# A change to a kernel

A Trainium2 kernel in raw Bass. Each change is traced through the code before it is run; then its result is given, and at the end why.

## The inputs

From the reference program:

~~~python
kernel_name = 'mk_xattn_ffn_d1_seqx_r2_0e7031'
~~~

The reference program's inputs, by name, type and shape:

~~~text
x: float32 [16, 256, 512]
ctx_1024: float32 [16, 256, 512]
L0_xattn_wq: float32 [512, 512]
L0_xattn_wk: float32 [512, 512]
L0_xattn_wv: float32 [512, 512]
L0_xattn_wo_w: float32 [512, 512]
L0_xattn_wo_b: float32 [512]
L0_ffn_W_in: float32 [512, 2048]
L0_ffn_b_in: float32 [2048]
L0_ffn_W_out: float32 [2048, 512]
L0_ffn_b_out: float32 [512]
~~~

## The kernel

This version passes the check below. Parts that the changes do not touch are left out, as marked.

~~~python
from contextlib import ExitStack
import numpy as np
import concourse.bass as bass
from concourse import mybir
ACT = mybir.ActivationFunctionType
ALU = mybir.AluOpType
AX_X = mybir.AxisListType.X
F32 = mybir.dt.float32
F32R = mybir.dt.float32r
BF16 = mybir.dt.bfloat16
F16 = mybir.dt.float16
I32 = mybir.dt.int32
ABSMAX = bass.bass_isa.ReduceOp.absmax
P = 128
NB, S, D = 16, 256, 512
H, DK = 16, 32
FF = 2048
TOK = NB * S
KC = D // P
NC4 = H // KC
WINDOW = 128
STACK = P // DK
MROW = 3 * DK
VW = DK + 1
GW = NC4 * VW
FC = FF // P
# ... lines 27 to 30 left out
SPILT = NT - KEPT
# ... lines 32 to 41 left out
def constants():
    half = D // 2
# ... lines 44 to 55 left out
def build(nc, t):
# ... lines 57 to 66 left out
    with ExitStack() as ctx:
# ... lines 68 to 72 left out
        ident = sb("ident", [P, P])
# ... lines 74 to 83 left out
        w_hi, w_lo = {}, {}
# ... lines 85 to 91 left out
        q_st = sb("q_st", [P, H, S], F32R, pa)
        k_st = sb("k_st", [P, H, S], F32R, pa)
        stage = sb("stage", [P, 2, KC, S], F32, pa)
        part_hi = {n: sb(n + "_hi", [P, KC, S], F32R, pa) for n in ("q", "k")}
        part_lo = {n: sb(n + "_lo", [P, KC, S], F32R, pa) for n in ("q", "k")}
        v_sb = sb("v_sb", [P, 2, 2, H, VW], F32, pa)
        probs = sb("probs", [P, 4, 2, S], F32, pa)
        t_hi = sb("t_hi", [P, KC, S], F32R, pa)
        t_lo = sb("t_lo", [P, KC, S], F32R, pa)
        ctx_raw = sb("ctx_raw", [P, KC, S], F32, pa)
        cT_hi = sb("cT_hi", [P, KC, S], F32R, pa)
        cT_lo = sb("cT_lo", [P, KC, S], F32R, pa)
# ... lines 104 to 106 left out
        x_res = sb("x_res", [P, 2, D], F32, pa)
        rt = sb("rt", [P, 2, 2, S], F32, pa)
        roped = sb("roped", [P, KC, S], F32, pa)
# ... lines 110 to 112 left out
        neg_max = sb("neg_max", [P, 2, P], F32, pa)
# ... lines 114 to 146 left out
        bank = [ctx.enter_context(nc.psum_tensor(f"bank{i}", [P, 512], F32)) for i in range(8)]
        ring = bank[0:2]
        kv_bank = bank[2:4]
        q_bank = bank[4:6]
        pv_bank = bank[6:8]
        c_in, ident_in, b_out_in = sem("c_in"), sem("ident_in"), sem("b_out_in")
        w_in = {n: sem("in_" + n) for n in ("wk", "wq", "wv", "wo")}
        w_hi_done, w_lo_done, const_done, sel_done = sem("w_hi_done"), sem("w_lo_done"), sem("const_done"), sem("sel_done")
# ... lines 155 to 159 left out
        ot_mm, ot_hi, ot_lo = sem("ot_mm"), sem("ot_hi"), sem("ot_lo")
        c_hi, c_lo = sem("c_hi"), sem("c_lo")
        v_mm, o_mm, v_done = sem("v_mm"), sem("o_mm"), sem("v_done")
        qk_mm = {n: sem(n + "_mm") for n in ("q", "k")}
        rope_step = {n: sem(f"rope_{n}_step") for n in ("q", "k")}
        hi_done = {n: sem(n + "_hi_done") for n in ("q", "k")}
        lo_done = {n: sem(n + "_lo_done") for n in ("q", "k")}
        stage_in = {n: sem(n + "_stage_in") for n in ("q", "k")}
        stacked = {n: sem(n + "_stacked") for n in ("q", "k")}
        s_mm, max_done, msplit, mT_mm, mT_done = (sem(n) for n in ("s_mm", "max_done", "msplit", "mT_mm", "mT_done"))
        st_mm, exp_done, p_ready, pv_mm = sem("st_mm"), sem("exp_done"), sem("p_ready"), sem("pv_mm")
        rec_done, onorm = sem("rec_done"), sem("onorm")
        xres_b, res_done = sem("xres_b"), sem("res_done")
        wq_chain, wq_round, wt_mm, wt_done = sem("wq_chain"), sem("wq_round"), sem("wt_mm"), sem("wt_done")
# ... lines 174 to 189 left out
        ROPE_OPS = 6
# ... lines 191 to 193 left out
        STAGED = 16 * (STACK - 1)
        SLOT = {"k": 0, "q": 1}
        ORDER = [NC4 * c + i for i in range(NC4) for c in range(KC)]
# ... lines 197 to 204 left out
        def wait(e, s, value):
            if isinstance(value, int) and value <= 0:
                return
            e.wait_ge(s, value)
        def chain(e, s, base, separate=False):
            n = [0]
            def link(ins):
# ... lines 212 to 214 left out
                if separate:
                    apart(e)
            link.count = n
            return link
        def rsqrt_seed(dve, link, v, r):
            link(dve.tensor_scalar(r.bitcast(I32), v.bitcast(I32), 1, None, ALU.logical_shift_right))
            link(dve.tensor_scalar(r.bitcast(I32), r.bitcast(I32), -1.0, RSQRT_SEED, ALU.mult, ALU.add))
        def rsqrt(e, link, v, r, tmp):
            for _ in range(3):
                link(e.tensor_tensor(tmp, r, r, ALU.mult))
                link(e.tensor_tensor(tmp, tmp, v, ALU.mult))
                link(e.tensor_scalar(tmp, tmp, -0.5, 1.5, ALU.mult, ALU.add))
                link(e.tensor_tensor(r, r, tmp, ALU.mult))
        def apart(e):
            e.sem_inc(passed, 1)
        v_flat = v_sb[:].rearrange("p a b h e -> p (a b h e)")[:, 0:KC * D]
        weight_stage = {"wk": v_flat.rearrange("p (c e) -> p c e", c=KC),
                        "wq": probs[:].rearrange("p a k q -> p a (k q)"),
                        "wv": stage[:].rearrange("p n (c a) t -> p (n c) (a t)", c=2),
                        "wo": probs[:].rearrange("p a k q -> p a (k q)")}
        block = ctx.enter_context(nc.Block())
# ... lines 236 to 243 stand in the diff
                sp.dma_start(x_ln[:], x_rows[bass.ds(j, 1)].rearrange("o p s d -> p (o s) d")).then_inc(xln_in, 16)
            def load_xres(j):
                wait(sp, x1_out, 16 * j)
                apart(sp)
                wait(sp, y2_done, 2 * j)
                sp.dma_start(x_res[:], x_rows[bass.ds(j, 1)].rearrange("o p s d -> p (o s) d")).then_inc(xres_in, 16)
            def store_x1(j):
                sp.wait_ge(res_done, 2 * j + 2)
                sp.dma_start(x1_rows[bass.ds(j, 1)].rearrange("o p s d -> p (o s) d"), x_res[:]).then_inc(x1_out, 16)
# ... lines 253 to 267 stand in the diff
            load_ctx(0)
            for n in ("wk", "wq", "wv"):
                sp.dma_start(weight_stage[n], wsrc[n]).then_inc(w_in[n], 16)
# ... lines 271 to 275 left out
            load_xln(1)
            load_ctx(1)
            load_win(0)
# ... lines 279 to 303 stand in the diff
                step(2 * i, True, True, True, True)
                step(2 * i + 1, True, True, True, True)
            for b in range(NB - 4, NB):
# ... lines 307 to 358 left out
        def _(pe):
            def split3(out, lhs, rhs, first, last):
                (l_hi, l_lo), (r_hi, r_lo) = lhs, rhs
                pe.matmul(out, l_hi, r_hi, start=first, stop=False)
                pe.matmul(out, l_hi, r_lo, start=False, stop=False)
                return pe.matmul(out, l_lo, r_hi, start=False, stop=last)
# ... lines 365 to 371 stand in the diff
            def o_transposes(j, s):
                if s == 0:
                    pe.wait_ge(onorm, NC4 * (j + 1))
                for c in range(KC):
                    mm = pe.transpose(pv_bank[s][:, c * P:(c + 1) * P], o_n[:, s, c].rearrange("p i d -> p (i d)"), ident[:])
                mm.then_inc(ot_mm, 1)
            def v_tile(j, s):
                pe.wait_ge(rope_step["k"], ROPE_OPS * (j + 1))
                for c in range(KC):
                    tok = slice(s * P, (s + 1) * P)
                    mm = split3(kv_bank[s][:], (cT_hi[:, c, tok], cT_lo[:, c, tok]),
                                (w_hi["wv"][:, c], w_lo["wv"][:, c]), c == 0, c == KC - 1)
# ... lines 384 to 395 stand in the diff
                dst = (kv_bank if which == "k" else q_bank)[half]
                w = "w" + which
                for a in range(2):
                    e = slice((2 * half + a) * P, (2 * half + a + 1) * P)
                    for c in range(KC):
# ... lines 401 to 416 stand in the diff
                        pe.wait_ge(stacked[name], NC4 * b + n // KC + 1)
                if n < 2:
                    wait(pe, exp_done, H * b)
                else:
                    pe.wait_ge(max_done, 2 * (H * b + n - 1))
                for qb in range(2):
# ... lines 423 to 434 stand in the diff
                    pe.wait_ge(mT_done, NC4 * b + n // KC + 1)
                if n < 2:
                    pe.wait_ge(max_done, 2 * H * (b + 1))
                else:
                    pe.wait_ge(exp_done, H * b + n - 1)
                for kb in range(2):
                    mm = pe.matmul(ring[n % 2][:, kb * S:(kb + 1) * S], k_st[:, ORDER[n], kb * P:(kb + 1) * P],
                                   q_st[:, ORDER[n]], start=True, stop=True)
                mm.then_inc(st_mm, 1)
            def weighted(b, par, n):
                i, c = n // KC, n % KC
# ... lines 446 to 454 stand in the diff
                    for kb in range(2):
                        mm = pe.matmul(pv_bank[i % 2][:, qb * GW + c * VW:qb * GW + (c + 1) * VW],
                                       probs[:, n % 4, kb, qb * P:(qb + 1) * P], v_sb[:, par, kb, ORDER[n]],
                                       start=kb == 0, stop=kb == 1)
                mm.then_inc(pv_mm, 1)
# ... lines 460 to 469 stand in the diff
            pe.wait_ge(ident_in, 16)
            pe.wait_ge(const_done, CONSTS)
            x_transposes(0, 0)
            x_transposes(0, 1)
            for i, which in enumerate(("k", "q")):
                pe.wait_ge(w_lo_done, i + 1)
                qk_tile(0, which, 0)
                qk_tile(0, which, 1)
            pe.wait_ge(w_lo_done, 3)
            v_tile(0, 0)
            v_tile(0, 1)
            pe.wait_ge(sel_done, 1)
# ... lines 482 to 520 stand in the diff
            def q_transposes(n, par):
                for u in range(SUB):
                    pe.wait_ge(z_round, SUB * n + u + 1)
# ... lines 524 to 526 left out
                    for c in range(KC):
                        mm = pe.transpose(bank[4 + c][:, u * P:(u + 1) * P], xq[:, par, u, c * P:(c + 1) * P], ident[:])
                mm.then_inc(qt_mm, 1)
            def hidden_chunk(n, par, f):
# ... lines 531 to 534 left out
                for c in range(KC):
                    for part in (qT_hi, qT_lo):
                        mm = pe.matmul(bank[f % 4][:], win_int[:, c, f * P:(f + 1) * P], part[:, par, c],
                                       start=c == 0 and part is qT_hi, stop=c == KC - 1 and part is qT_lo)
                mm.then_inc(h_mm, 1)
# ... lines 540 to 554 left out
            def tile_c(i, par):
                wait(pe, y_done, SUB * (i - 1))
                for f in range(FC):
                    pe.wait_ge(ghi_done, FC * i + f + 1)
                    pe.wait_ge(glo_done, FC * i + f + 1)
                    for u in range(SUB):
                        for part in (g_hi, g_lo):
                            mm = pe.matmul(bank[4 * par + u][:], part[:, f % 4, u * P:(u + 1) * P], wout_int[:, f],
                                           start=f == 0 and part is g_hi, stop=f == FC - 1 and part is g_lo)
                    mm.then_inc(y_mm, 1)
# ... lines 565 to 570 left out
        def _(act):
            def split_hi(which, j):
                act.wait_ge(rope_step[which], ROPE_OPS * (j + 1))
                wait(act, stage_in[which], STAGED * NC4 * j)
                act.copy(part_hi[which][:], roped[:]).then_inc(hi_done[which], 1)
            def ctx_hi(j):
                act.wait_ge(ctx_in, 16 * (j + 1))
                wait(act, v_mm, 2 * j)
                act.copy(cT_hi[:], ctx_raw[:]).then_inc(c_hi, 1)
            def norm1(j):
                act.wait_ge(ln1_chain, LN_SC * (j + 1))
                for s in range(2):
                    act.activation(x_ln[:, s], x_ln[:, s], ACT.Identity, bias=nmr[:, s:s + 1],
                                   scale=rstd[:, s:s + 1]).then_inc(ln1_norm, 1)
            def lead(src, s, done):
                act.copy(t_hi[:, :, s * P:(s + 1) * P], src[s][:].rearrange("p (c t) -> p c t", c=KC)).then_inc(done, 1)
            def xt_lead(j, s):
                act.wait_ge(xt_mm, 2 * j + s + 1)
                lead(q_bank, s, xt_hi)
            def ot_lead(j, s):
                act.wait_ge(ot_mm, 2 * j + s + 1)
                lead(pv_bank, s, ot_hi)
            def v_copy(j, par, s):
                act.wait_ge(v_mm, 2 * j + s + 1)
                act.copy(v_sb[:, par, s, :, 0:DK], kv_bank[s][:].rearrange("p (h d) -> p h d", h=H)).then_inc(v_done, 1)
            def centre(j, s):
                if s == 0:
                    act.wait_ge(ln2_chain, LN2_OPS * (j + 1) - 1)
                    wait(act, dmax_done, 2 * j)
                act.activation(rt[:, s].rearrange("p c t -> p (c t)"), x_res[:, s], ACT.Identity, bias=mv[:, 1, s, 0:1], scale=-1.0).then_inc(y2_done, 1)
# ... lines 601 to 611 stand in the diff
                act.activation(probs[:, n % 4].rearrange("p k q -> p (k q)"), ring[n % 2][:], ACT.Exp,
                               scale=SCORE_SCALE).then_inc(exp_done, 1)
            act.wait_ge(xln_in, 16)
            norm1(0)
            ctx_hi(0)
            xt_lead(0, 0)
            xt_lead(0, 1)
            def weight_hi(n):
                act.wait_ge(w_in[n], 16)
                act.copy(w_hi[n][:], weight_stage[n]).then_inc(w_hi_done, 1)
            for n in ("wk", "wq", "wv"):
                weight_hi(n)
            split_hi("k", 0)
            split_hi("q", 0)
            weight_hi("wo")
# ... lines 627 to 645 stand in the diff
                    ot_lead(b - 1, 1)
# ... lines 647 to 664 stand in the diff
            ot_lead(NB - 1, 0)
            ot_lead(NB - 1, 1)
            centre(NB - 1, 0)
            centre(NB - 1, 1)
            act.wait_ge(y2_done, 2 * NB)
            act.drain().then_inc(a_done, 1)
            act.wait_ge(a_done, 4)
# ... lines 672 to 678 left out
            def lead(n, par):
                act.wait_ge(qt_mm, n + 1)
                for c in range(KC):
                    act.copy(qT_hi[:, par, c], bank[4 + c][:]).then_inc(qt_hi, 1)
            def tile_b(n, par, spilt, more):
                for f in range(FC):
                    act.wait_ge(h_mm, FC * n + f + 1)
                    if spilt:
# ... lines 687 to 692 left out
                        dst = h_ring[:, f % 4]
                    else:
                        dst = h_kept[:, (n - SPILT) * FC + f]
                    act.activation(dst, bank[f % 4][:], ACT.Gelu, bias=b_in[:, f:f + 1],
# ... lines 697 to 717 left out
            def lead_c(i, f):
# ... lines 719 to 723 left out
                act.copy(g_hi[:, f % 4], h_int[:, f % 4]).then_inc(ghi_done, 1)
# ... lines 725 to 745 left out
        def _(dve):
            def moments(link, src, which):
                for s in range(2):
                    link(dve.bn_stats(bn[:, which, s], src[:, s]))
                for s in range(2):
                    apart(dve)
                    link(dve.bn_aggr(mv[:, which, s], bn[:, which, s]))
            def ln1_moments(j):
                dve.wait_ge(xln_in, 16 * (j + 1))
                wait(dve, ln1_chain, LN_SC * j)
                link = chain(dve, ln1_moment, LN_ST * j)
                moments(link, x_ln, 0)
                wait(dve, ln1_norm, 2 * j)
                apart(dve)
                link(dve.tensor_scalar(veps[:], mv[:, 0, :, 1], EPS, None, ALU.add))
                rsqrt_seed(dve, link, veps[:], rstd[:])
                assert link.count[0] == LN_ST
            def ln2_moments(j):
                dve.wait_ge(res_done, 2 * (j + 1))
                wait(dve, y2_done, 2 * j)
                link = chain(dve, ln2_chain, LN2_OPS * j)
                moments(link, x_res, 1)
                link(dve.tensor_copy(ln2_mv[:, bass.ds(2 * j, 2)], mv[:, 1]))
                assert link.count[0] == LN2_OPS
# ... lines 770 to 772 left out
                                  apply_absolute_value=True).then_inc(dmax_done, 1)
            def residual(j, s):
# ... lines 775 to 781 stand in the diff
                apart(dve)
                for qb in range(2):
                    sc = ring[n % 2][:, qb * S:(qb + 1) * S]
                    dve.tensor_tensor_reduce(sc, sc, mask[:, qb], 1.0, NEG, ALU.add, ALU.max,
                                             row_max[:, qb, h:h + 1]).then_inc(max_done, 1)
            def split_max(b):
                dve.wait_ge(max_done, 2 * H * (b + 1))
                dve.tensor_scalar(neg_max[:, :, MROW:MROW + H].bitcast(F32R), row_max[:], -1.0, None, ALU.mult).then_inc(msplit, 1)
# ... lines 790 to 800 stand in the diff
                cos, sin = rope[:, 0], rope[:, 1]
                s = rope_step[which]
# ... lines 803 to 812 stand in the diff
                dve.tensor_tensor(roped[:, 2 * half:2 * half + 2], rt[:, 0], rt[:, 1],
                                  (ALU.subtract, ALU.add)[half]).then_inc(s, 1)
                dve.wait_ge(s, base + 3)
            def rest(src, s, lead, count, done):
                dve.wait_ge(lead, count)
                tok = slice(s * P, (s + 1) * P)
                dve.tensor_tensor(t_lo[:, :, tok], src[s][:].rearrange("p (c t) -> p c t", c=KC),
                                  t_hi[:, :, tok].bitcast(F32), ALU.subtract).then_inc(done, 1)
            def xt_rest(j, s):
                rest(q_bank, s, xt_hi, 2 * j + s + 1, xt_lo)
            def ot_rest(j, s):
                rest(pv_bank, s, ot_hi, 2 * j + s + 1, ot_lo)
            def normalise(b, i):
                src = pv_bank[i % 2][:, 0:2 * GW].rearrange("p (q c e) -> p q c e", q=2, c=KC)
                dve.wait_ge(pv_mm, H * b + KC * (i + 1))
                wait(dve, onorm, NC4 * b + i)
                dve.reciprocal(o_rec[:], src[:, :, :, DK:VW]).then_inc(rec_done, 1)
                dve.wait_ge(rec_done, NC4 * b + i + 1)
                dve.tensor_tensor(o_n[:, :, :, i], src[:, :, :, 0:DK], o_rec[:].to_broadcast([P, 2, KC, DK]), ALU.mult).then_inc(onorm, 1)
            def quantise_win(b):
                dve.wait_ge(win_in, 16 * (b + 1))
                wait(dve, wq_round, 2 * b)
                link = chain(dve, wq_chain, WQ_OPS * b)
                link(dve.tensor_reduce(w_s[:, 0:1], w_raw[:], AX_X, ALU.max, apply_absolute_value=True))
                link(dve.tensor_scalar(w_s[:, 1:2], w_s[:, 0:1], QMIN, None, ALU.max))
                link(dve.reciprocal(w_s[:, 2:3], w_s[:, 1:2]))
                link(dve.tensor_scalar(w_s[:, 3:4], w_s[:, 2:3], 127.0, None, ALU.mult))
                link(dve.tensor_copy(win_amax[:, bass.ds(b, 1)], w_s[:, 1:2]))
                assert link.count[0] == WQ_OPS
            ln1_moments(0)
            dve.memset(neg_max[:], 0.0).then_inc(const_done, 1)
            dve.memset(magic_c[:], MAGIC).then_inc(const_done, 1)
            dve.wait_ge(ident_in, 16)
            dve.tensor_copy(ident_b[:], ident[:]).then_inc(const_done, 1)
            dve.wait_ge(const_done, CONSTS)
            def weight_lo(i, n):
                dve.wait_ge(w_hi_done, i + 1)
                dve.tensor_tensor(w_lo[n][:], weight_stage[n], w_hi[n][:].bitcast(F32), ALU.subtract).then_inc(w_lo_done, 1)
            xt_rest(0, 0)
            xt_rest(0, 1)
            for i, n in enumerate(("wk", "wq", "wv")):
                weight_lo(i, n)
            dve.wait_ge(w_lo_done, 1)
            dve.memset(v_sb[:, :, :, :, DK:VW], 1.0).then_inc(ones_done, 1)
            dve.wait_ge(c_in, 16 * TABLES)
            for which in ("k", "q"):
                rotate(0, which, 0)
# ... lines 860 to 880 stand in the diff
                        for work in between[n // 2]:
# ... lines 882 to 902 stand in the diff
            ot_rest(NB - 1, 0)
            ot_rest(NB - 1, 1)
# ... lines 905 to 908 left out
            link(dve.tensor_scalar(veps2[:], ln2_mv[:, :, 1], EPS, None, ALU.add))
# ... lines 910 to 929 left out
            def round_tile(n, par):
                for u in range(SUB):
                    dve.wait_ge(z_done, SUB * n + u + 1)
                    dve.tensor_scalar(xq[:, par, u], xq[:, par, u], MAGIC, MAGIC, ALU.add, ALU.subtract).then_inc(z_round, 1)
            def rest(n, par):
                for c in range(KC):
                    dve.wait_ge(qt_hi, KC * n + c + 1)
                    dve.tensor_tensor(qT_lo[:, par, c], bank[4 + c][:], qT_hi[:, par, c], ALU.subtract).then_inc(qt_lo, 1)
            def quantise_wout(j, par):
# ... lines 939 to 948 left out
                link(dve.tensor_scalar(wo_raw[:, par], wo_raw[:, par], s[:, 3:4], MAGIC, ALU.mult, ALU.add))
                link(dve.tensor_scalar(wout_int[:, bass.ds(j, 1)].rearrange("p o d -> p (o d)"), wo_raw[:, par], MAGIC,
                                       wout_pow[:, col], ALU.subtract, ALU.mult))
                assert link.count[0] == WO_OPS
# ... lines 953 to 986 left out
            def integers(i, f):
                dve.wait_ge(hint_done, FC * i + f + 1)
                dve.tensor_scalar(h_int[:, f % 4], h_int[:, f % 4], MAGIC, wout_man[:, f:f + 1],
                                  ALU.subtract, ALU.mult).then_inc(g_done, 1)
            def result(i, par):
                dve.wait_ge(y_mm, FC * (i + 1))
                dve.wait_ge(xc_b, SUB * (i + 1))
                for u in range(SUB):
# ... lines 995 to 998 left out
                    dve.scalar_tensor_tensor(out=o_out[:, u % 2], in0=bank[4 * par + u][:], scalar=tiny[:, 6:7],
                                             in1=xq[:, par, u], op0=ALU.mult, op1=ALU.add).then_inc(y_done, 1)
            def tile_c(i, par, has_last):
                for f in range(FC):
                    integers(i, f)
                    dve.wait_ge(ghi_done, FC * i + f + 1)
                    dve.tensor_tensor(g_lo[:, f % 4], h_int[:, f % 4], g_hi[:, f % 4], ALU.subtract).then_inc(glo_done, 1)
# ... lines 1006 to 1010 left out
                tile_c(2 * i, 0, True)
                tile_c(2 * i + 1, 1, True)
# ... lines 1013 to 1024 stand in the diff
                    pool.tensor_tensor(x_res[:, s], x_res[:, s], wo_b[:], ALU.add).then_inc(xres_b, 1)
            def ln1_scale(j):
                pool.wait_ge(ln1_moment, LN_ST * (j + 1))
                link = chain(pool, ln1_chain, LN_SC * j, separate=True)
                apart(pool)
                rsqrt(pool, link, veps[:], rstd[:], nt_t[:])
                link(pool.tensor_tensor(nmr[:], mv[:, 0, :, 0], rstd[:], ALU.mult))
                link(pool.tensor_scalar(nmr[:], nmr[:], -1.0, None, ALU.mult))
                assert link.count[0] == LN_SC
            def round_win(b):
                pool.wait_ge(wq_chain, WQ_OPS * (b + 1))
                wait(pool, wt_mm, b)
                apart(pool)
                pool.tensor_scalar(w_raw[:], w_raw[:], w_s[:, 3:4], MAGIC, ALU.mult, ALU.add).then_inc(wq_round, 1)
                pool.wait_ge(wq_round, 2 * b + 1)
                apart(pool)
                pool.tensor_scalar(w_q[:], w_raw[:], MAGIC, None, ALU.subtract).then_inc(wq_round, 1)
            def band(b, n):
                pool.wait_ge(exp_done, H * b + n + 1)
                apart(pool)
                lower, upper = probs[:, n % 4, 0, P:2 * P], probs[:, n % 4, 1, 0:P]
                pool.affine_select(out=lower, in_=lower, compare_op=ALU.is_ge, fill=0.0, base=0,
                                   pattern=[[-1, P]], channel_multiplier=1).then_inc(p_ready, 1)
# ... lines 1048 to 1076 stand in the diff
            pool.drain().then_inc(a_done, 1)
            pool.wait_ge(a_done, 4)
            pool.wait_ge(bset, 1)
# ... lines 1080 to 1083 left out
            def bias_tile(i, par):
                pool.wait_ge(xc_in[par], 8 * i + (16 if par == 0 else 8))
                for u in range(SUB):
                    pool.tensor_tensor(xq[:, par, u], xq[:, par, u], b_out[:], ALU.add).then_inc(xc_b, 1)
# ... lines 1088 to 1090 left out
_WEIGHTS = {"wq": "L0_xattn_wq", "wk": "L0_xattn_wk", "wv": "L0_xattn_wv", "wo": "L0_xattn_wo_w"}
def kernel(**inputs):
# ... lines 1093 to 1095 left out
    arrays = {"x": a["x"].reshape(TOK, D), "ctxT": a["ctx_1024"].reshape(TOK, D).T}
# ... lines 1097 to 1108 left out
    t["out"] = nc.dram_tensor("out_0", (TOK, D), F32, kind="ExternalOutput").ap()
    build(nc, t)
    r = _run(nc, [{"in_" + n: v for n, v in arrays.items()}], core_ids=[0])
    return r.results[0]["out_0"].reshape(NB, S, D)
~~~

## The check

Each version is built for the chip and then run in the instruction-level simulator with its race detector on. The run must end, and the outputs must be finite and agree with the reference within bounds. A version can fail by a data race, a semaphore race, a deadlock, NaN or inf, wrong values, a read of memory that it has not written, or a refusal by the build. The simulator fills memory that was never written with NaN and refuses most reads of bytes that still belong to an earlier tile.

## Change 1, to the kernel above

~~~diff
--- before.py
+++ after.py
@@ -236,8 +236,7 @@
         @block.sync
         def _(sp):
             def load_ctx(j):
-                wait(sp, c_hi, j)
-                wait(sp, c_lo, j)
+                wait(sp, c_lo, 2 * j)
                 sp.dma_start(ctx_raw[:], ctx_cols[:, :, bass.ds(j * S, S)]).then_inc(ctx_in, 16)
             def load_xln(j):
                 wait(sp, xt_mm, 2 * j)
@@ -253,15 +252,14 @@
             def load_win(j):
                 wait(sp, wq_round, 2 * j)
                 sp.dma_start(w_raw[:], win_rows[bass.ds(j, 1)].rearrange("o p d -> p (o d)")).then_inc(win_in, 16)
-            def stage_group(j, i):
+            def stage_group(n, j, i):
                 rows = slice(DK * i, DK * (i + 1))
-                for n, blocks in (("k", (part_hi, part_lo, part_hi)), ("q", (part_hi, part_hi, part_lo))):
-                    if i == 0:
-                        sp.wait_ge(lo_done[n], j + 1)
-                        apart(sp)
-                    wait(sp, stacked[n], NC4 * j + i)
-                    for r, part in enumerate(blocks):
-                        sp.dma_start(stage[DK * r:DK * (r + 1), SLOT[n]], part[n][rows].bitcast(F32)).then_inc(stage_in[n], 16)
+                if i == 0:
+                    sp.wait_ge(lo_done[n], 2 * (j + 1))
+                    apart(sp)
+                wait(sp, stacked[n], NC4 * j + i)
+                for r, part in enumerate({"k": (part_hi, part_lo, part_hi), "q": (part_hi, part_hi, part_lo)}[n]):
+                    sp.dma_start(stage[DK * r:DK * (r + 1), SLOT[n]], part[n][rows].bitcast(F32)).then_inc(stage_in[n], 16)
             wsrc = {n: t[n].rearrange("(c p) e -> p c e", p=P) for n in ("wk", "wq", "wv", "wo")}
             load_xln(0)
             sp.dma_start(ident[:], t["c_ident"]).then_inc(ident_in, 16)
@@ -279,25 +277,33 @@
             sp.wait_ge(w_lo_done, 2)
             sp.dma_start(weight_stage["wo"], wsrc["wo"]).then_inc(w_in["wo"], 16)
             sp.wait_ge(w_lo_done, 3)
-            stage_group(0, 0)
-            stage_group(0, 1)
+            stage_group("k", 0, 0)
+            stage_group("q", 0, 0)
+            stage_group("k", 0, 1)
+            stage_group("q", 0, 1)
             load_ctx(2)
+            stage_group("k", 0, 2)
+            stage_group("k", 0, 3)
             def step(b, has_o, has_proj, has_xt, has_next):
-                stage_group(b, 2)
+                stage_group("q", b, 2)
                 if has_o:
                     load_xres(b - 1)
+                stage_group("q", b, 3)
                 if has_xt:
                     load_xln(b + 2)
-                stage_group(b, 3)
+                if has_proj:
+                    stage_group("k", b + 1, 0)
+                    stage_group("k", b + 1, 1)
+                    stage_group("q", b + 1, 0)
+                    stage_group("k", b + 1, 2)
                 if has_next:
                     load_ctx(b + 3)
                 if has_proj:
-                    stage_group(b + 1, 0)
+                    stage_group("q", b + 1, 1)
+                    stage_group("k", b + 1, 3)
+                    load_win(b + 1)
                 if has_o:
                     store_x1(b - 1)
-                if has_proj:
-                    stage_group(b + 1, 1)
-                    load_win(b + 1)
             step(0, False, True, True, True)
             step(1, True, True, True, True)
             with sp.Fori(1, NB // 2 - 2) as i:
@@ -365,7 +371,8 @@
             def x_transposes(j, s):
                 if s == 0:
                     pe.wait_ge(ln1_norm, 2 * j + 2)
-                wait(pe, rope_step["q"], ROPE_OPS * j)
+                    wait(pe, wt_done, j - 1)
+                    wait(pe, rope_step["q"], ROPE_OPS * j)
                 for c in range(KC):
                     mm = pe.transpose(q_bank[s][:, c * P:(c + 1) * P], x_ln[:, s, c * P:(c + 1) * P], ident[:])
                 mm.then_inc(xt_mm, 1)
@@ -384,12 +391,11 @@
                 mm.then_inc(v_mm, 1)
             def qk_tile(j, which, half):
                 src = (t_hi, t_lo) if which == "q" else (cT_hi, cT_lo)
-                if which == "k" and half == 0:
-                    pe.wait_ge(c_hi, j + 1)
-                    pe.wait_ge(c_lo, j + 1)
-                    wait(pe, mT_done, NC4 * (j - 1))
-                elif which == "k":
-                    wait(pe, wt_done, j - 1)
+                if which == "k":
+                    if half == 0:
+                        pe.wait_ge(c_hi, j + 1)
+                        pe.wait_ge(c_lo, 2 * (j + 1))
+                    wait(pe, res_done, 2 * (j - 2) + half - 1)
                 elif half == 0:
                     pe.wait_ge(xt_hi, 2 * j + 2)
                     pe.wait_ge(xt_lo, 2 * j + 2)
@@ -401,16 +407,25 @@
                         mm = split3(dst[:, a * S:(a + 1) * S], (w_hi[w][:, c, e], w_lo[w][:, c, e]),
                                     (src[0][:, c], src[1][:, c]), c == 0, c == KC - 1)
                 mm.then_inc(qk_mm[which], 1)
-            def o_tile(j, s):
-                if s == 0:
-                    pe.wait_ge(ot_hi, 2 * (j + 1))
-                    pe.wait_ge(ot_lo, 2 * (j + 1))
-                    pe.wait_ge(w_lo_done, 4)
-                for c in range(KC):
+            def o_products(j, has_proj):
+                for s in range(2):
                     tok = slice(s * P, (s + 1) * P)
-                    mm = split3(pv_bank[s][:], (t_hi[:, c, tok], t_lo[:, c, tok]),
-                                (w_hi["wo"][:, c], w_lo["wo"][:, c]), c == 0, c == KC - 1)
-                mm.then_inc(o_mm, 1)
+                    if s == 0:
+                        pe.wait_ge(ot_hi, 2 * (j + 1))
+                        pe.wait_ge(ot_lo, 2 * (j + 1))
+                        pe.wait_ge(w_lo_done, 4)
+                    if has_proj:
+                        pe.wait_ge(v_done, 2 * (j + 2) + s + 1)
+                    else:
+                        pe.wait_ge(res_done, 2 * j)
+                    for c in range(KC):
+                        parts = ((t_hi, "hi"), (t_hi, "lo"), (t_lo, "hi"))
+                        for m, (part, w) in enumerate(parts):
+                            mm = pe.matmul(kv_bank[s][:], part[:, c, tok], (w_hi if w == "hi" else w_lo)["wo"][:, c],
+                                           start=c == 0 and m == 0, stop=c == KC - 1 and m == 2)
+                            if c == KC - 1 and m == 2:
+                                mm.then_inc(o_mm, 1)
+                            yield
             def scores(b, n):
                 if n % KC == 0:
                     for name in ("k", "q"):
@@ -423,12 +438,11 @@
                     mm = pe.matmul(ring[n % 2][:, qb * S:(qb + 1) * S], q_st[0:MROW, ORDER[n], qb * P:(qb + 1) * P],
                                    k_st[0:MROW, ORDER[n]], start=True, stop=True)
                 mm.then_inc(s_mm, 1)
-            def max_transposes(b, has_proj):
+            def max_transposes(b):
                 pe.wait_ge(msplit, 2 * (b + 1))
-                if has_proj:
-                    pe.wait_ge(v_done, 2 * b + 3)
+                wait(pe, ot_lo, 2 * b)
                 for qb in range(2):
-                    mm = pe.transpose(kv_bank[0][:, qb * P:(qb + 1) * P], neg_max[:, qb], ident[:])
+                    mm = pe.transpose(pv_bank[1][:, qb * P:(qb + 1) * P], neg_max[:, qb], ident[:])
                 mm.then_inc(mT_mm, 1)
             def scores_t(b, n):
                 if n % KC == 0:
@@ -446,9 +460,9 @@
                 pe.wait_ge(p_ready, 2 * (H * b + n + 1))
                 if n == 0:
                     pe.wait_ge(v_done, 2 * (b + 1))
-                    wait(pe, res_done, 2 * b - 1)
+                    wait(pe, ot_lo, 2 * b - 1)
                 elif n == KC:
-                    wait(pe, res_done, 2 * b)
+                    pe.wait_ge(mT_done, NC4 * (b + 1))
                 elif c == 0:
                     pe.wait_ge(onorm, NC4 * b + i - 1)
                 for qb in range(2):
@@ -460,10 +474,10 @@
             def w_transposes(b, has_proj):
                 pe.wait_ge(wq_round, 2 * (b + 1))
                 if has_proj:
-                    pe.wait_ge(v_done, 2 * b + 4)
+                    pe.wait_ge(rope_step["q"], ROPE_OPS * (b + 2))
                 else:
                     pe.wait_ge(wt_done, b)
-                dst = kv_bank[1][:].bitcast(BF16)
+                dst = q_bank[0][:].bitcast(BF16)
                 for c in range(KC):
                     mm = pe.transpose(dst[:, c * P:(c + 1) * P], w_q[:, c * P:(c + 1) * P], ident_b[:])
                 mm.then_inc(wt_mm, 1)
@@ -482,39 +496,40 @@
             pe.wait_ge(ones_done, 1)
             LAG = 3
             def step(b, par, has_c, has_o, has_proj, has_xt):
-                tiles = []
-                if has_proj:
-                    tiles += [lambda: (x_transposes(b + 1, 0), x_transposes(b + 1, 1), qk_tile(b + 1, "k", 0)),
-                              lambda: qk_tile(b + 1, "k", 1),
-                              lambda: qk_tile(b + 1, "q", 0), lambda: qk_tile(b + 1, "q", 1)]
+                tiles = [[] for _ in range(H // 2)]
+                if has_proj:
+                    tiles[0] += [lambda: qk_tile(b + 1, "k", 0)]
+                    tiles[1] += [lambda: qk_tile(b + 1, "k", 1), lambda: x_transposes(b + 1, 0), lambda: x_transposes(b + 1, 1)]
                 if has_o:
-                    tiles += [lambda: (o_transposes(b - 1, 0), o_transposes(b - 1, 1))]
-                if has_proj:
-                    tiles += [lambda: v_tile(b + 1, 0), lambda: v_tile(b + 1, 1)]
-                n = 0
-                for tile in tiles:
-                    for _ in range(2):
-                        scores(b, n)
-                        n += 1
-                    tile()
-                while n < H:
+                    tiles[2] += [lambda: o_transposes(b - 1, 0), lambda: o_transposes(b - 1, 1)]
+                if has_proj:
+                    tiles[3] += [lambda: qk_tile(b + 1, "q", 0)]
+                    tiles[4] += [lambda: qk_tile(b + 1, "q", 1)]
+                    tiles[6] += [lambda: v_tile(b + 1, 0)]
+                    tiles[7] += [lambda: v_tile(b + 1, 1)]
+                for n in range(H):
                     scores(b, n)
-                    n += 1
-                if has_o:
-                    o_tile(b - 1, 0)
-                    o_tile(b - 1, 1)
-                max_transposes(b, has_proj)
+                    if n % 2:
+                        for tile in tiles[n // 2]:
+                            tile()
+                max_transposes(b)
+                heavy = o_products(b - 1, has_proj) if has_o else iter(())
+                for _ in range(5):
+                    next(heavy, None)
                 for n in range(H + LAG):
                     if n < H:
                         scores_t(b, n)
+                    for _ in range(1 + (n % 4 == 0)):
+                        next(heavy, None)
                     if n >= LAG:
                         weighted(b, par, n - LAG)
+                assert next(heavy, "none") == "none"
                 w_transposes(b, has_proj)
             steps(pe, step)
             o_transposes(NB - 1, 0)
             o_transposes(NB - 1, 1)
-            o_tile(NB - 1, 0)
-            o_tile(NB - 1, 1)
+            for _ in o_products(NB - 1, False):
+                pass
             pe.wait_ge(res_done, 2 * NB)
             pe.drain().then_inc(a_done, 1)
             pe.wait_ge(a_done, 4)
@@ -601,11 +616,11 @@
             def max_copy(b, i):
                 act.wait_ge(mT_mm, b + 1)
                 act.copy(q_st[MROW:P, i::NC4, :],
-                         kv_bank[0][MROW:P, 0:S].rearrange("p (o t) -> p o t", o=1).to_broadcast([P - MROW, KC, S])).then_inc(mT_done, 1)
-            def stack_late(j, i):
-                for n, st in (("k", k_st), ("q", q_st)):
-                    act.wait_ge(stage_in[n], STAGED * (NC4 * j + i + 1))
-                    act.copy(st[0:MROW, i::NC4, :], stage[0:MROW, SLOT[n]]).then_inc(stacked[n], 1)
+                         pv_bank[1][MROW:P, 0:S].rearrange("p (o t) -> p o t", o=1).to_broadcast([P - MROW, KC, S])).then_inc(mT_done, 1)
+            def stack_q(j, i):
+                act.wait_ge(stage_in["q"], STAGED * (NC4 * j + i + 1))
+                wait(act, st_mm, H * (j - 1) + KC * (i + 1))
+                act.copy(q_st[0:MROW, i::NC4, :], stage[0:MROW, SLOT["q"]]).then_inc(stacked["q"], 1)
             def softmax_exp(b, n):
                 act.wait_ge(st_mm, H * b + n + 1)
                 wait(act, pv_mm, H * b + n - 3)
@@ -627,19 +642,19 @@
             v_copy(0, 0, 0)
             v_copy(0, 0, 1)
             ctx_hi(1)
-            norm1(1)
+            stack_q(0, 0)
+            stack_q(0, 1)
             def step(b, par, has_c, has_o, has_proj, has_xt):
+                stack_q(b, 2)
                 if has_c:
                     centre(b - 2, 0)
                     centre(b - 2, 1)
                 if has_proj:
+                    norm1(b + 1)
+                stack_q(b, 3)
+                if has_proj:
                     xt_lead(b + 1, 0)
                     xt_lead(b + 1, 1)
-                stack_late(b, 2)
-                if has_xt:
-                    norm1(b + 2)
-                stack_late(b, 3)
-                if has_proj:
                     split_hi("k", b + 1)
                 if has_o:
                     ot_lead(b - 1, 0)
@@ -647,18 +662,20 @@
                 if has_proj:
                     v_copy(b + 1, 1 - par, 0)
                     v_copy(b + 1, 1 - par, 1)
-                if has_xt:
-                    ctx_hi(b + 2)
-                if has_proj:
-                    split_hi("q", b + 1)
                 max_copy(b, 0)
                 for n in range(H):
                     softmax_exp(b, n)
                     if n in (1, 3, 5):
                         max_copy(b, (n + 1) // 2)
+                    if n == 4 and has_proj:
+                        split_hi("q", b + 1)
+                    if n == 8 and has_xt:
+                        ctx_hi(b + 2)
+                    if n in (12, 14) and has_proj:
+                        stack_q(b + 1, (n - 12) // 2)
                 act.wait_ge(wt_mm, b + 1)
                 act.copy(win_int[:, :, bass.ds(b * P, P)],
-                         kv_bank[1][:].bitcast(BF16)[:, 0:D].rearrange("p (c f) -> p c f", c=KC)).then_inc(wt_done, 1)
+                         q_bank[0][:].bitcast(BF16)[:, 0:D].rearrange("p (c f) -> p c f", c=KC)).then_inc(wt_done, 1)
             steps(act, step)
             centre(NB - 2, 0)
             centre(NB - 2, 1)
@@ -775,7 +792,7 @@
                 dve.wait_ge(o_mm, 2 * j + s + 1)
                 if s == 0:
                     dve.wait_ge(xres_b, 2 * (j + 1))
-                dve.tensor_tensor(x_res[:, s], pv_bank[s][:], x_res[:, s], ALU.add).then_inc(res_done, 1)
+                dve.tensor_tensor(x_res[:, s], kv_bank[s][:], x_res[:, s], ALU.add).then_inc(res_done, 1)
             def row_maxima(b, n):
                 h = ORDER[n]
                 dve.wait_ge(s_mm, H * b + n + 1)
@@ -790,11 +807,10 @@
                 dve.wait_ge(msplit, 2 * b + 1)
                 dve.scalar_tensor_tensor(out=neg_max[:, :, MROW + H:P].bitcast(F32R), in0=row_max[:], scalar=-1.0,
                                          in1=neg_max[:, :, MROW:MROW + H], op0=ALU.mult, op1=ALU.subtract).then_inc(msplit, 1)
-            def stack_early(j, i):
-                for n, st in (("k", k_st), ("q", q_st)):
-                    dve.wait_ge(stage_in[n], STAGED * (NC4 * j + i + 1))
-                    wait(dve, st_mm, H * (j - 1) + KC * (i + 1))
-                    dve.tensor_copy(st[0:MROW, i::NC4, :], stage[0:MROW, SLOT[n]]).then_inc(stacked[n], 1)
+            def stack_k(j, i):
+                dve.wait_ge(stage_in["k"], STAGED * (NC4 * j + i + 1))
+                wait(dve, st_mm, H * (j - 1) + KC * (i + 1))
+                dve.tensor_copy(k_st[0:MROW, i::NC4, :], stage[0:MROW, SLOT["k"]]).then_inc(stacked["k"], 1)
             def rotate(j, which, half):
                 base = ROPE_OPS * j + 3 * half
                 a, b = (z[:].rearrange("p (c s) -> p c s", c=2) for z in (q_bank if which == "q" else kv_bank))
@@ -803,10 +819,10 @@
                 if half == 0:
                     dve.wait_ge(qk_mm[which], 2 * (j + 1))
                     if which == "k":
-                        wait(dve, lo_done["q"], j)
+                        wait(dve, lo_done["q"], 2 * j)
                         wait(dve, dmax_done, 2 * (j - 2))
                     else:
-                        dve.wait_ge(lo_done["k"], j + 1)
+                        dve.wait_ge(lo_done["k"], 2 * (j + 1))
                 dve.tensor_tensor(rt[:, 0], a, (cos, sin)[half], ALU.mult).then_inc(s, 1)
                 dve.tensor_tensor(rt[:, 1], b, (sin, cos)[half], ALU.mult).then_inc(s, 1)
                 dve.wait_ge(s, base + 2)
@@ -860,21 +876,18 @@
                 rotate(0, which, 1)
             weight_lo(3, "wo")
             ln1_moments(1)
-            stack_early(0, 0)
-            stack_early(0, 1)
+            for i in range(NC4):
+                stack_k(0, i)
             def step(b, par, has_c, has_o, has_proj, has_xt):
                 between = {p: [] for p in range(H // 2)}
-                if has_proj:
-                    between[0] += [lambda: xt_rest(b + 1, 0), lambda: xt_rest(b + 1, 1)]
                 if has_c:
                     between[0] += [lambda: largest(b - 2, 0), lambda: largest(b - 2, 1)]
-                if has_xt:
-                    between[1] += [lambda: ln1_moments(b + 2)]
-                if has_proj:
-                    for p, which, half in ((2, "k", 0), (3, "k", 1), (6, "q", 0)):
-                        between[p] += [lambda which=which, half=half: rotate(b + 1, which, half)]
+                if has_proj:
+                    between[1] += [lambda: rotate(b + 1, "k", 0)]
+                    between[2] += [lambda: xt_rest(b + 1, 0), lambda: xt_rest(b + 1, 1)]
+                    between[3] += [lambda: rotate(b + 1, "k", 1)]
                 if has_o:
-                    between[5] += [lambda: ot_rest(b - 1, 0), lambda: ot_rest(b - 1, 1)]
+                    between[6] += [lambda: ot_rest(b - 1, 0), lambda: ot_rest(b - 1, 1)]
                 for n in range(H):
                     row_maxima(b, n)
                     if n % 2:
@@ -882,21 +895,27 @@
                             work()
                 split_max(b)
                 if has_proj:
+                    rotate(b + 1, "q", 0)
                     rotate(b + 1, "q", 1)
+                    stack_k(b + 1, 0)
+                quantise_win(b)
+                normalise(b, 0)
+                if has_xt:
+                    ln1_moments(b + 2)
+                if has_proj:
+                    stack_k(b + 1, 1)
                 if has_o:
                     residual(b - 1, 0)
+                normalise(b, 1)
+                if has_proj:
+                    stack_k(b + 1, 2)
+                normalise(b, 2)
+                if has_o:
                     residual(b - 1, 1)
-                quantise_win(b)
-                normalise(b, 0)
-                if has_o:
                     ln2_moments(b - 1)
-                if has_proj:
-                    stack_early(b + 1, 0)
-                normalise(b, 1)
-                normalise(b, 2)
                 normalise(b, 3)
                 if has_proj:
-                    stack_early(b + 1, 1)
+                    stack_k(b + 1, 3)
             steps(dve, step)
             largest(NB - 2, 0)
             largest(NB - 2, 1)
@@ -1013,12 +1032,16 @@
             result(NT - 1, 1)
         @block.gpsimd
         def _(pool):
-            def split_lo(which, j):
-                pool.wait_ge(hi_done[which], j + 1)
-                pool.tensor_tensor(part_lo[which][:], roped[:], part_hi[which][:].bitcast(F32), ALU.subtract).then_inc(lo_done[which], 1)
-            def ctx_lo(j):
-                pool.wait_ge(c_hi, j + 1)
-                pool.tensor_tensor(cT_lo[:], ctx_raw[:], cT_hi[:].bitcast(F32), ALU.subtract).then_inc(c_lo, 1)
+            def split_lo(which, j, half):
+                c = slice(2 * half, 2 * half + 2)
+                if half == 0:
+                    pool.wait_ge(hi_done[which], j + 1)
+                pool.tensor_tensor(part_lo[which][:, c], roped[:, c], part_hi[which][:, c].bitcast(F32), ALU.subtract).then_inc(lo_done[which], 1)
+            def ctx_lo(j, half):
+                c = slice(2 * half, 2 * half + 2)
+                if half == 0:
+                    pool.wait_ge(c_hi, j + 1)
+                pool.tensor_tensor(cT_lo[:, c], ctx_raw[:, c], cT_hi[:, c].bitcast(F32), ALU.subtract).then_inc(c_lo, 1)
             def bias_x(j):
                 pool.wait_ge(xres_in, 16 * (j + 1))
                 for s in range(2):
@@ -1048,29 +1071,32 @@
                 pool.affine_select(out=upper, in_=upper, compare_op=ALU.is_ge, fill=0.0, base=0,
                                    pattern=[[1, P]], channel_multiplier=-1).then_inc(p_ready, 1)
             ln1_scale(0)
-            ctx_lo(0)
+            ctx_lo(0, 0)
+            ctx_lo(0, 1)
             pool.wait_ge(c_in, 16 * TABLES)
-            pool.wait_ge(c_lo, 1)
+            pool.wait_ge(c_lo, 2)
             pool.tensor_copy(k_st[MROW:P], sel[MROW:P].rearrange("p (h o) -> p h o", o=1).to_broadcast([P - MROW, H, S])).then_inc(sel_done, 1)
             pool.wait_ge(sel_done, 1)
-            split_lo("k", 0)
-            split_lo("q", 0)
-            ctx_lo(1)
-            ln1_scale(1)
+            for which in ("k", "q"):
+                split_lo(which, 0, 0)
+                split_lo(which, 0, 1)
+            ctx_lo(1, 0)
+            ctx_lo(1, 1)
             def step(b, par, has_c, has_o, has_proj, has_xt):
+                if has_proj:
+                    ln1_scale(b + 1)
                 if has_o:
                     bias_x(b - 1)
-                if has_xt:
-                    ln1_scale(b + 2)
-                if has_proj:
-                    split_lo("k", b + 1)
-                if has_xt:
-                    ctx_lo(b + 2)
-                if has_proj:
-                    split_lo("q", b + 1)
+                if has_proj:
+                    split_lo("k", b + 1, 0)
+                    split_lo("k", b + 1, 1)
                 for n in range(H):
                     band(b, n)
-                    if n == 8:
+                    if n in (5, 6) and has_proj:
+                        split_lo("q", b + 1, n - 5)
+                    if n in (9, 11) and has_xt:
+                        ctx_lo(b + 2, (n - 9) // 2)
+                    if n == 13:
                         round_win(b)
             steps(pool, step)
             bias_x(NB - 1)
~~~

### Trace

1. Hunks in order.
 - SP `load_ctx` waits only `c_lo` at 2*j. `stage_group(n, j, i)` handles one of k or q and waits `lo_done[n]` at 2*(j+1). The SP step order is rewritten.
 - PE `x_transposes` gains `wt_done`. `qk_tile` k waits `res_done`. `o_tile` becomes the generator `o_products` into `kv_bank`. `max_transposes` moves to `pv_bank[1]` and `w_transposes` to `q_bank[0]`.
 - PE `step` places its tiles in slots: k0 in 0, k1 and x transposes in 1, o transposes in 2, q0 in 3, q1 in 4, v in 6 and 7.
 - ACT: `max_copy` and the `win_int` copy change banks, `stack_q` replaces `stack_late`, and norm1, xt_lead, split_hi q and ctx_hi move.
 - DVE: `residual` reads `kv_bank`, `stack_k` replaces `stack_early`, and rotate, xt_rest, ot_rest, ln1_moments and residual move.
 - Pool: `split_lo` and `ctx_lo` run in halves, with two increments each.

2. Do the doubled counts agree? `c_lo` reaches 2(j+1) after `ctx_lo(j, 1)`; `load_ctx(j)` waits 2j and `qk_tile` waits 2*(j+1). `c_lo` follows `c_hi` through `pool.wait_ge(c_hi, j + 1)`, so the dropped `c_hi` wait is covered. `lo_done` is waited at 2*(j+1) in `stage_group`, and at 2*j and 2*(j+1) in `rotate`. The counts agree.

3. Stage slots: three DMAs of 16 per group make STAGED = 48. Group i waits `stacked[n]` at 4j+i, so only one group per slot is in flight. `stack_q(0, 0)` waits 48 and `stack_q(1, 0)` waits 48*5 = 240. The counts match the SP issue order k00, q00, k01, q01, k02, k03, then q02 and q03 in step 0.

4. Does `kv_bank` carry its users in order? For b = 2, `qk_tile(3, "k", 0)` waits `res_done` at 2*1-1 = 1, and half 1 waits 2: `residual(0, 0)` and `residual(0, 1)`. `o_products(0)` in step 1 waits `v_done` at 4+s+1, that is 5 and 6, the copies of v(2). For b = 1 the `res_done` wait is empty, but `c_hi` at 3 comes from `ctx_hi(2)`, queued on ACT behind `v_copy(1)`; the PSUM page states that the ScalarE queue is strict FIFO. That order is carried.

5. `q_bank[0]`: `w_transposes(b)` waits `rope_step["q"]` at 6*(b+2), so rope q of b+1 has read the bank. `x_transposes(b+2)` waits `wt_done` at b+1, which is the copy out of it. Closed by `wait(pe, wt_done, j - 1)`.

6. `pv_bank[1]`: `max_transposes(b)` waits `ot_lo` at 2b, so `ot_rest(b-1, 1)` has read the bank. `weighted` at n = 4 waits `mT_done` at 4(b+1), all four copies. `weighted` at n = 0 uses bank 0 under `ot_lo` at 2b-1. Sound.

7. Now `t_hi` and `t_lo`, shared by the x transposes (read by `qk_tile` q) and the o transposes (read by `o_products`). The writers of `t_hi` are `xt_lead(b+1, s)` and `ot_lead(b-1, s)` on ACT. PE order in step b is: scores 0..5, then `o_transposes(b-1, 0)` and `(b-1, 1)` in slot 2, scores 6 and 7, `qk_tile(b+1, "q", 0)` in slot 3, scores 8 and 9, `qk_tile(b+1, "q", 1)` in slot 4. The old list put both q tiles before the o transposes, so `ot_mm` then also said that the q tiles had finished reading `t_hi`.

8. What does `ot_lead(b-1, 0)` wait for now? `act.wait_ge(ot_mm, 2 * j + s + 1)`, then `act.copy(t_hi[:, :, s * P:(s + 1) * P], ...)`. With b = 1: `ot_mm` at 1, raised in slot 2, before either q tile of j = 2 is issued. So `ot_mm` no longer covers the reads `(src[0][:, c], src[1][:, c])` of `t_hi`, which span all 256 tokens.

9. Could an earlier ACT wait supply the order? Before `ot_lead(0, 0)` in step 1, ACT has `stack_q(1, 2)`, `norm1(2)`, `stack_q(1, 3)`, `xt_lead(2, 0)`, `xt_lead(2, 1)` and `split_hi("k", 2)`. The last waits `rope_step["k"]` at 18, raised by `rotate(2, "k", 1)` in DVE slot 3, after `row_maxima(1, 7)`. That needs `s_mm` at 24, which PE raises at `scores(1, 7)`, still ahead of `qk_tile(2, "q", 0)`. The `stage_in["k"]` wait at 192 concerns batch 0. None is raised after a q tile. A `qk_mm["q"]` wait would supply the order, and the printed `ot_lead` and `lead` contain none.

10. Does PE bind the two from its own side? `qk_tile` q half 0 waits `xt_hi` and `xt_lo` at 2j+2 = 6, which order it after `xt_lead` and `xt_rest`, not before `ot_lead`. Half 1 comes after scores 8 and 9, which wait for row maxima 7 and 8; DVE computes maximum 8 only after `rotate(2, "k", 1)`. So ACT may run `split_hi` and `ot_lead(0, 0)` while q tile half 0 streams or half 1 has yet to start. Half 1 would then multiply the attention output's lead part with x's `t_lo`. The access is a write by ACT to `t_hi` against reads by PE, unordered from step 1 on.

11. `t_lo` by contrast: `ot_rest(b-1, s)` sits in DVE slot 6, after `row_maxima(b, 13)`, which needs `scores(b, 13)`, behind q half 1 on PE. That buffer is ordered.

12. Could something hang before step 1 reaches this? Step 0 on SP: `stage_group("q", 0, 2)` needs `stack_q(0, 1)`, in the ACT prologue. `load_xln(2)` needs `xt_mm` 4 from PE slot 1, after `norm1(1)`, which needs `ln1_scale(1)` at the Pool step top and `ln1_moments(1)` in the DVE prologue. k groups of 1 need `split_lo("k", 1)`, before the bands. q group (1, 0) needs Pool n = 5 and 6; ACT's `split_hi("q", 1)` at n = 4 precedes exp 5. `load_ctx(3)` needs Pool n = 9 and 11, then `stack_q(1, 1)` at n = 14 follows `stack_q(1, 0)` at 12. DVE's `stack_k(1, 2)` needs `st_mm` 12, and `weighted` 8 needs only `normalise(0, 0)`. No cycle appears.

13. `o_products` count: 2*4*3 = 24 yields. Five early, then 19 trips plus an extra at n = 0, 4, 8, 12, 16, giving 24 more, so it is exhausted before the assert. Its operands are the old ones.

14. Weighing: banks, counts and queue order hold in the places traced. The fault is `ot_lead` overwriting `t_hi` with nothing ordering it after the q projection's reads, first in step 1 and in each later step that has a projection. The missing order exists on every schedule, so a race detector is expected to report it before any comparison of values.

Verdict before the run: it fails with a data race (chance of passing: 6 in 100).

### Result

The version failed with a data race.

~~~text
RaceCondition: Single-core race (core 0)
WRITE(t_hi) without proper synchronization with prior op READ(t_hi) which is PE instruction #501, but this WRITE is only synchronized with PE instructions through #470.
Prior Instruction I-1653 :  PE Matmult out=[dt.float32@bank5_set:[[512, 128], [1, 256]]] in=[dt.float32r@t_hi_set:[[1024, 128], [1, 256]], dt.float32r@wq_lo_set+256:[[2048, 128], [1, 128]]] start_tensor_calc=False stop_tensor_calc=False tile_size=(128, 128) tile_position=(0, 0) 
Current Instruction I-5488 : ACT TensorCopy wait:S[ot_mm]>=1 out=[dt.float32r@t_hi_set:[[1024, 128], [256, 4], [1, 128]]] in=[dt.float32@bank6_set:[[512, 128], [1, 512]]]  update:S[ot_hi]++1
~~~

## Trying a fix

Steps 7 to 9 found this. ACT I-5488 is `ot_lead(0, 0)` with `ot_mm>=1`; PE I-1653, #501, is `qk_tile(2, "q", 1)` reading `t_hi` into bank5, `q_bank[1]`, past the synchronized #470. A wait for `qk_mm["q"]` at 2 * (b + 2) supplies the order.

~~~diff
--- before.py
+++ after.py
@@ -658,4 +658,6 @@
                     split_hi("k", b + 1)
                 if has_o:
+                    if has_proj:
+                        act.wait_ge(qk_mm["q"], 2 * (b + 2))
                     ot_lead(b - 1, 0)
                     ot_lead(b - 1, 1)
~~~

Both q tiles of b+1 then finish before ACT overwrites `t_hi`; steps without a projection keep `ot_mm`, which suffices there. The count is two per batch, 2 * (b + 2). The new wait needs `xt_lead`, earlier on ACT, and row maxima ahead of `ot_rest` on DVE, so no cycle appears. The remaining risk is a second fault hidden by the first; the other buffers, banks and stage groups trace as ordered. Chance of passing: 84 in 100.

The patched version passed the check.

The run confirms that the wait closes the race and that no second fault was hidden behind it in the simulator; the patched version was not run on a chip. It cures the fault: both ACT copies now follow both q tiles. The changed slots stay. Given up is the overlap of `ot_lead` with the q tiles; the `v_copy` calls behind it wait for the v tiles, which PE issues after the q tiles in any case. Placing the o transposes after slot 4 on PE would be another place to mend (not run).

## Why change 1 failed

Some wait on ACT ahead of `ot_lead` must order its write of `t_hi` after the last read of the old contents. In the earlier kernel both q tiles stood before the o transposes in `tiles`, so `ot_mm` covered them.

The rule is from the message and the Trainium skill's architecture overview: engines run independently, and unsynchronised access to shared memory is a real hazard. A chip could compute wrong values from it too (not run).

The trace in hindsight. Steps 7 to 9 decided it: `ot_mm` lost its cover of the q tiles, and ACT's other waits reach only `scores(1, 7)`. The distance from #470 to #501 fits that: 24 products of half 0, 4 score matmuls and 3 products of half 1 make 31.

Step 9 is false at "The `stage_in["k"]` wait at 192 concerns batch 0": `split_hi("k", 2)` waits 48*4*2 = 384, through batch 1's staging.

Step 10 is false at "scores 8 and 9, which wait for row maxima 7 and 8": `max_done` at 46 and 48 means maxima 6 and 7. So half 1 need not follow `rotate(2, "k", 1)`. Its last but one sentence is loose as well: half 1 multiplies `t_hi` and `t_lo` each with weights and sums the products, so it would mix the two sources rather than multiply one with the other.

None of these slips changes the finding. No deadlock came before the race; the patched version, which leaves the bank moves alone, supports steps 4 to 6 in the simulator.

To carry over. When a reorder moves the reads of a buffer on an engine, list every buffer whose overwrite was ordered by the semaphore of later work on that engine, and check that this semaphore, or another wait ahead of the write, still orders the write after the last read of the old contents.
